# A change to a kernel

A Trainium2 kernel in Tile. Each change is traced through the code before it is run; then its result is given, and at the end why.

## The inputs

From the reference program:

~~~python
kernel_name = 'mk_xattn_ffn_d1_seqx_r4_f78b94'
~~~

The reference program's inputs, by name, type and shape:

~~~text
x: float32 [4, 512, 256]
ctx_1024: float32 [4, 1024, 256]
mask_BxS2_ik0: int32 [4, 1024]
L0_xattn_w_q: float32 [256, 256]
L0_xattn_w_k: float32 [256, 256]
L0_xattn_w_v: float32 [256, 256]
L0_xattn_w_o: float32 [256, 256]
L0_ffn_ln1_weight: float32 [256]
L0_ffn_ln1_bias: float32 [256]
L0_ffn_ln2_weight: float32 [256]
L0_ffn_ln2_bias: float32 [256]
L0_ffn_qkv_weight: float32 [384, 256]
L0_ffn_proj_weight: float32 [256, 256]
L0_ffn_router_weight: float32 [8, 256]
L0_ffn_moe_w1: float32 [8, 256, 512]
L0_ffn_moe_w2: float32 [8, 512, 256]
~~~

## The kernel

This version passes the check below. Parts that the changes do not touch are left out, as marked.

~~~python
from contextlib import ExitStack
import concourse.bass as bass
import concourse.tile as tile
from concourse import mybir
from concourse._compat import with_exitstack
F32 = mybir.dt.float32
I32 = mybir.dt.int32
AF = mybir.ActivationFunctionType
ALU = mybir.AluOpType
AX = mybir.AxisListType
PSUM = bass.MemoryType.PSUM
ENGINE = mybir.EngineType
P = 128
B, S, SK, D = 4, 512, 1024, 256
H, DK, KVH, REP = 16, 16, 4, 4
E, F = 8, 512
NQT = S // P
NKC = SK // P
NC = H // 4
KC = D // P
M = B * NC
EPS = 1e-5
SCALE = 0.25
# ... lines 24 to 33 stand in the diff
C_FOLD = C_ROPE + SK
C_ID = C_FOLD + P
# ... lines 36 to 42 left out
class Plan:
    def __init__(self):
        self.pieces = []
    def add(self, cost, first, last, f, *args, behind=None, lag=1, also=None):
        waits = [(n, l) for n, l in ((behind, lag), (also, 1)) if n is not None]
        self.pieces.append([cost, first, last, f, args, waits, None])
        return len(self.pieces) - 1
    def chain(self, first, last, pieces, behind=None):
        slack = last - first - sum(lag for _, lag, _, _ in pieces)
        at = first
        for n, (cost, lag, f, args) in enumerate(pieces):
            at += lag
            behind = self.add(
                cost, at, at + max(slack * (n + 1) // len(pieces), 0), f, *args, behind=behind, lag=lag
            )
        return behind
    def spread(self, start, end):
        steps = {T: [] for T in range(start, end)}
        left = sorted(range(len(self.pieces)), key=lambda n: (self.pieces[n][2], n))
        for T in range(start, end):
# ... lines 63 to 67 left out
            for n in list(left):
                cost, first, last, f, args, waits, _ = self.pieces[n]
                done = [(self.pieces[k][6], lag) for k, lag in waits]
# ... lines 71 to 76 left out
        assert not left, [self.pieces[n] for n in left]
# ... lines 78 to 100 left out
):
    nc = tc.nc
    keep = ctx.enter_context(tc.tile_pool(name="keep", bufs=1))
    k2 = ctx.enter_context(tc.tile_pool(name="k2", bufs=2))
    k3 = ctx.enter_context(tc.tile_pool(name="k3", bufs=3))
    psw = ctx.enter_context(tc.tile_pool(name="psw", bufs=4, space=PSUM))
    pss = ctx.enter_context(tc.tile_pool(name="pss", bufs=3, space=PSUM))
    pso = ctx.enter_context(tc.tile_pool(name="pso", bufs=1, space=PSUM))
    def bank(name):
        return psw.tile([P, 512], F32, tag="w", name=name)
    ident = keep.tile([P, P], F32, name="ident")
    rank = keep.tile([P, E], F32, name="rank")
    xt = keep.tile([P, B, NQT, D], F32, name="xt")
    wo_sb = keep.tile([P, KC, D], F32, name="wo_sb")
    qkv_sb = keep.tile([P, KC, 384], F32, name="qkv_sb")
    proj_sb = keep.tile([P, KC, D], F32, name="proj_sb")
# ... lines 117 to 122 stand in the diff
        nc.gpsimd.tensor_tensor(r, v, power.to_broadcast([P, n]), ALU.pow)
        return r
# ... lines 125 to 129 left out
    def statistics(src, n, tag, name):
        st = k2.tile([P, n, 6], F32, tag=f"st{tag}", name=f"st{name}")
        mv = k2.tile([P, n, 2], F32, tag=f"mv{tag}", name=f"mv{name}")
# ... lines 133 to 136 left out
    def transposed(dst, src, name, weight=None):
        ps = bank(name)
# ... lines 139 to 159 left out
        for _, count in pattern:
# ... lines 161 to 166 left out
    table = tc.dram_tile([E * TOKENS, ROW], F32, name="table")
    filled, scattered, padded = [], [], []
# ... lines 169 to 176 left out
        before = named["before"] = keep.tile([P, P], F32, name="before")
# ... lines 178 to 200 left out
    def after(inst, others):
        for o in others:
            tc.add_manual_dep(
                inst.ins,
                o.ins.name,
                mybir.DependencyInfo(mybir.DependencyClass.Sync, mybir.DependencyReason.DATA),
                reason="rows of a table",
            )
    keys, values, norms = {}, {}, {}
    HALF = 2 * H
    def norms_of(b):
        mv = statistics(lambda i: xt[:, b, i, :], NQT, "n", f"n{b}")
# ... lines 213 to 218 left out
        norms[b] = mv, flat, power_of(flat, 2 * NQT, "n", f"n{b}")
    def norms_end(b):
        mv, flat, r = norms[b]
        newton(flat, r, 2 * NQT, "n", f"n{b}")
        both = k2.tile([P, NQT], F32, tag="both", name=f"both{b}")
# ... lines 224 to 230 stand in the diff
            return k2.tile([P, B - 1, HALF, DK], F32, tag="pr", name=name, bufs=1)
# ... lines 232 to 250 stand in the diff
        yield
        if h == 0:
            keys[b] = keep.tile([P, NQT, KVH * DK], F32, tag=f"keys{b}", name=f"keys{b}")
            values[b] = keep.tile([P, NQT, KVH * DK], F32, tag=f"values{b}", name=f"values{b}")
        q = k2.tile([P, 2, D], F32, tag="q", name=f"q{n}", bufs=1)
        for i in range(2):
            ps = bank(f"psq{n}_{i}")
            for c in range(KC):
                nc.tensor.matmul(
                    ps[:, :384],
                    hT[:, c, i * P : (i + 1) * P],
                    qkv_sb[:, c, :],
                    start=(c == 0),
# ... lines 264 to 271 stand in the diff
                kv[j][:, t0 : t0 + 2, :]
                .rearrange("p t (k d) -> p (t k) d", d=DK)
# ... lines 274 to 276 left out
        def grouped(x):
            return x.rearrange("p (k r) d -> p k r d", r=REP)
        if b == 0:
            yield
            yield
            yield
            at = k2.tile([P, HALF, DK], F32, tag="at", name=f"at{n}", bufs=1)
            nc.gpsimd.tensor_copy(grouped(at), of_batch(values, 0))
# ... lines 285 to 291 stand in the diff
                    grouped(pr[:, j]),
                    grouped(q.rearrange("p i (h d) -> p (i h) d", d=DK)),
                    of_batch(keys, j),
# ... lines 295 to 300 stand in the diff
            over = [P, b + 1, HALF]
# ... lines 302 to 307 stand in the diff
            nc.vector.reciprocal(top, top)
            nc.vector.tensor_tensor(sc, sc, top.unsqueeze(1).to_broadcast(over), ALU.mult)
            yield
            at = k2.tile([P, HALF, DK], F32, tag="at", name=f"at{n}", bufs=1)
# ... lines 312 to 318 stand in the diff
                    .unsqueeze(3)
# ... lines 320 to 328 stand in the diff
        yield
        h2 = k2.tile([P, 2, D], F32, tag="h2", name=f"h2{n}", bufs=1)
# ... lines 331 to 356 left out
        rows = k2.tile([P, 2, ROW], F32, tag="rows", name=f"rows{n}")
        for i in range(2):
            nc.vector.tensor_scalar(
# ... lines 360 to 365 stand in the diff
        ps = bank(f"psl{n}")
        for i in range(2):
            for c in range(KC):
# ... lines 369 to 376 left out
        lg = k2.tile(small, F32, tag="lg", name=f"lg{n}")
        m = k2.tile([P, 2, 1], F32, tag="m", name=f"m{n}")
# ... lines 379 to 384 stand in the diff
        nc.vector.reciprocal(m, m)
        nc.vector.tensor_tensor(lg, lg, m.to_broadcast(small), ALU.mult)
        cand = k2.tile(small, F32, tag="cand", name=f"cand{n}")
# ... lines 388 to 390 left out
        def largest(dst, src):
            nc.vector.tensor_reduce(m, src, AX.X, ALU.max)
            nc.vector.tensor_tensor(cand, src, m.to_broadcast(small), ALU.is_equal)
            nc.vector.tensor_tensor(cand, cand, ranks, ALU.mult)
# ... lines 395 to 400 stand in the diff
        nc.vector.tensor_tensor(chosen, picks[:, 0], picks[:, 1], ALU.add)
        nc.vector.tensor_tensor(rows[:, :, D : D + E], lg, chosen, ALU.mult)
# ... lines 403 to 408 stand in the diff
        nc.tensor.matmul(ps[:, E : 2 * E], before, chosen[:, 1, :], start=True, stop=False)
# ... lines 410 to 427 left out
        index = k2.tile([P, 2, 2], I32, tag="index", name=f"index{n}")
# ... lines 429 to 450 left out
        inst = nc.gpsimd.indirect_dma_start(
            out=table,
            out_offset=bass.IndirectOffsetOnAxis(ap=index, axis=0),
            in_=rows,
            in_offset=None,
            bounds_check=E * TOKENS - 1,
            oob_is_err=False,
        )
        tc.declare_no_dep(inst.ins, group=name, reason="each writes rows of its own")
# ... lines 460 to 463 left out
        spot = k2.tile(small, F32, tag="spot", name="spot", bufs=1)
        big = k2.tile(small, F32, tag="big", name="big", bufs=1)
        first = k2.tile(small, F32, tag="first", name="first", bufs=1)
# ... lines 467 to 473 left out
        index = k2.tile(small, I32, tag="pads", name="pads", bufs=1)
# ... lines 475 to 493 left out
    planned = {}
    def plan_list(pool, T, name, last):
        base, base0, count = named["base"], named["base0"], named["count"]
        n = pool.tile([P, E], F32, tag=f"ln{name}", name=f"ln{name}")
# ... lines 498 to 504 stand in the diff
            n.unsqueeze(2).to_broadcast(over),
# ... lines 506 to 512 left out
        end = pool.tile([P, 1], F32, tag=f"lend{name}", name=f"lend{name}")
# ... lines 514 to 525 left out
        hot = pool.tile([P, T, E], F32, tag=f"hot{T}", name=f"hot{name}")
# ... lines 527 to 546 left out
        at = pool.tile([P, 2, T], I32, tag=f"list{T}", name=f"list{name}")
        nc.vector.tensor_copy(at, sums)
        if last:
            valid = pool.tile([P, T], F32, tag="valid", name=f"valid{name}")
            nc.vector.tensor_scalar(valid, count[:, 0:T], end, None, ALU.is_le)
# ... lines 552 to 557 stand in the diff
    def divide(m):
        b, g = divmod(m, NC)
        if g == 0:
            on[b] = keep.tile([P, NQT, D], F32, tag="on", name=f"on{b}")
        ps = bank(f"psd{m}")
# ... lines 563 to 578 left out
    def project_o(b, t):
        h, i = divmod(t, 2)
        ps = bank(f"psp{b}_{t}")
# ... lines 582 to 589 left out
        nc.vector.tensor_tensor(xt[:, b, t, :], ps[:, 0:D], xt[:, b, t, :], ALU.add)
    halves = {(b, h): half(b, h) for b in range(B) for h in range(2)}
# ... lines 592 to 608 stand in the diff
            )
        nc.scalar.dma_start(out=ident, in_=consts[:, C_ID : C_ID + P])
        nc.scalar.dma_start(out=mask_sb, in_=mask.rearrange("b (k p) -> (b k) p", p=P))
# ... lines 612 to 626 left out
        for i, v in enumerate((ln1_w, ln1_b, ln2_w, ln2_b)):
# ... lines 628 to 640 stand in the diff
        kept = a1.tile([P, B * NKC], F32, name="kept")
# ... lines 642 to 648 stand in the diff
                ps[:, kc * 2 * DK : (kc + 1) * 2 * DK],
# ... lines 650 to 659 stand in the diff
            for i in range(2):
                engine.tensor_tensor(
                    r[:, :, i::2],
                    src[:, :, 1 - i :: 2],
                    over(f[:, DK + i : 2 * DK : 2]),
                    ALU.mult,
                )
# ... lines 667 to 673 stand in the diff
                kept[:, b * NKC : (b + 1) * NKC].unsqueeze(2).to_broadcast([P, NKC, 2 * DK]),
                ALU.mult,
# ... lines 676 to 679 left out
        def project_k(b, kc):
# ... lines 681 to 683 left out
            for c in range(KC):
                nc.tensor.matmul(
                    ps[:, 0:D],
                    context(b, kc, c),
                    wk_sb[:, c, :],
# ... lines 689 to 706 stand in the diff
                    spot[:, 4 * g : 4 * g + 4, :].rearrange("p j d -> p (j d)"),
# ... lines 708 to 714 stand in the diff
            for c in range(KC):
                nc.tensor.matmul(
                    ps[:, 0:D],
                    context(b, kc, c),
                    wv_sb[:, c, :],
                    start=(c == 0),
# ... lines 721 to 727 stand in the diff
            mv = statistics(lambda i: xt[:, b, i, :], NQT, "x", f"x{b}")
            v = k2.tile([P, NQT], F32, tag="vx", name=f"vx{b}")
            minus = k2.tile([P, NQT], F32, tag="minus", name=f"minus{b}")
# ... lines 731 to 733 left out
        def statistics_x_end(b):
            minus, v, r = xstat[b]
            newton(v, r, NQT, "x", f"x{b}")
# ... lines 737 to 743 stand in the diff
                engine.tensor_scalar(
                    xn[b, h][:, i, :],
                    xt[:, b, t, :],
                    minus[:, t : t + 1],
                    r[:, t : t + 1],
                    ALU.add,
# ... lines 750 to 761 stand in the diff
                    ps[:, 0:D],
                    xnT[b, h][:, c, i * P : (i + 1) * P],
                    wq_sb[:, c, :],
# ... lines 765 to 784 stand in the diff
                nc.vector.tensor_copy(q, ps)
            else:
                nc.scalar.copy(q, ps)
            (q2 if with_maximum else q1)[m] = q
        def maximum(m, c, j):
            b, g = divmod(m, NC)
            t, h = divmod(c, 2)
            if m not in mx:
                mx[m] = a2.tile([P, NQT, 4, 2], F32, tag="mx", name=f"mx{m}")
            rows = slice(32 * j, 32 * j + 32)
            ps = bank(f"psm{m}_{c}_{j}")
# ... lines 796 to 802 stand in the diff
            nc.vector.tensor_reduce(mx[m][:, t, j, h : h + 1], ps, AX.X, ALU.max)
# ... lines 804 to 818 stand in the diff
            )
            ex[m, kc, j] = a2.tile([P, S], F32, tag="ex", name=f"ex{m}_{kc}_{j}", bufs=8)
            nc.scalar.activation(ex[m, kc, j], ps, AF.Exp, scale=SCALE)
        def products(m, kc):
            b, g = divmod(m, NC)
            if kc == 0:
                av[m] = pso.tile([P, S], F32, tag="av", name=f"av{m}")
# ... lines 826 to 832 stand in the diff
                )
            if kc == NKC - 1:
                oraw[m] = k2.tile([P, S], F32, tag="oraw", name=f"oraw{m}", bufs=1)
                nc.scalar.copy(oraw[m], av[m])
# ... lines 837 to 842 left out
        plan = Plan()
        START, END = -AHEAD, 8 * M + 2
        divided = [plan.add(0.45, 8 * m + 9, 8 * m + 10, divide, m) for m in range(M)]
        for b in range(B):
            first = 32 * b - 32
            if b:
                turned = []
                for kc in range(NKC):
                    p = plan.add(
# ... lines 852 to 857 left out
                        also=turned[kc - KRING] if kc >= KRING else None,
                    )
                    turned.append(
                        plan.add(0.45, first, first + 6 + 11 * kc // 5, transpose_k, b, kc, behind=p, lag=2)
                    )
                p = plan.add(0, first + 1, first + 1, statistics_x, b)
                p = plan.add(0, first + 3, first + 3, statistics_x_end, b, behind=p)
                for h in range(2):
                    p = plan.add(0, first + 4, first + 10 + 3 * h, normalize_x, b, h, behind=p)
                    p = plan.add(0.45, first, first + 12 + 3 * h, transpose_x, b, h, behind=p, lag=2)
                    for t in (2 * h, 2 * h + 1):
                        p = plan.add(0.86, first, first + 13 + 3 * h + t % 2, project_q, b, t, behind=p)
            for kc in range(NKC):
                start = max(32 * b - 32 - 2 + kc if kc < 4 else 32 * b - 6 + kc - 4, START + 1)
                p = plan.add(0.86, start, 32 * b + kc - 2, project_v, b, kc)
                if kc == 3 and b + 1 < B:
                    plan.add(0, start, 32 * b + 2, load_ctx, b + 1, 1, behind=p, lag=0)
                if kc == 7 and b + 2 < B:
# ... lines 876 to 879 left out
            for h in range(2):
                q = plan.add(0.45, 32 * b + 34, 32 * b + 36 + h, transpose_o, b, h, behind=p)
                for t in (2 * h, 2 * h + 1):
# ... lines 883 to 894 stand in the diff
        for m in range(M):
            if m:
                plan.add(0.45, 8 * m - AHEAD - 7, 8 * m - AHEAD - 1, transpose_q, m, False)
# ... lines 898 to 900 left out
        for e in range(E):
            plan.add(0, 2 + 5 * e, 2 + 5 * e, fill, e)
# ... lines 903 to 912 stand in the diff
                project_k(0, kc)
# ... lines 914 to 918 left out
            if kc >= 2:
                transpose_k(0, kc - 2)
        for h in range(2):
            normalize_x(0, h)
        for h in range(2):
# ... lines 924 to 992 stand in the diff
            nc.tensor.matmul(
                ps,
                xT_of[k][:, c, :],
                w1_sb[:, bass.ds(where + c * F, F)],
# ... lines 997 to 1012 stand in the diff
                ps,
                hT_of[k][:, f * P : (f + 1) * P],
                w2_sb[:, bass.ds(weights_of[k] + f * D, D)],
# ... lines 1016 to 1063 stand in the diff
            yield
            for t in (2 * h, 2 * h + 1):
                project_o(B - 1, t)
            yield
        going = []
# ... lines 1069 to 1075 stand in the diff
                if next(g, StopIteration) is StopIteration:
                    going.remove(g)
# ... lines 1078 to 1092 stand in the diff
            n += 1
        else:
# ... lines 1095 to 1148 left out
def kernel(**inputs):
# ... lines 1150 to 1154 left out
    for name, a in _laid_out(inputs).items():
        a = np.ascontiguousarray(a)
        arrays[f"in_{name}_dram"] = a
        args.append(
            nc.dram_tensor(
# ... lines 1160 to 1162 left out
    args.append(nc.dram_tensor("out_0_dram", (B, S, D), F32, kind="ExternalOutput").ap())
# ... lines 1164 to 1167 left out
~~~

## The check

Each version is built for the chip and then run in the instruction-level simulator with its race detector on. The run must end, and the outputs must be finite and agree with the reference within bounds. A version can fail by a data race, a semaphore race, a deadlock, NaN or inf, wrong values, a read of memory that it has not written, or a refusal by the build. The simulator fills memory that was never written with NaN and refuses most reads of bytes that still belong to an earlier tile. Tile gives a tile its slot at its first write; tiles of one tag take their slots in the order in which the code first writes them, while other ready work may be reordered; a deadlock over slots is found when the kernel is built. The race detector takes semaphore waits and drains, with what follows from them, as order. Queue order serves between TensorE's matmuls and transposes, except in the row-tile case below; on another engine it does not order a compute instruction's write after an earlier compute instruction's read, whatever the distance. It also counts as data races, when nothing orders them, two engines on one PSUM bank and 32-partition quadrant, reads included; two matmuls from different row tiles of one tiling mode into one bank and quadrant; and two Pool instructions in which different Q7 cores both read or both write the same 16 partitions, the cores being counted from each operand's start partition. A wait on an engine's compute instruction covers its earlier compute instructions. Most reads of SBUF or PSUM bytes last written under another tensor's name are refused, padding included.

## Change 1, to the kernel above

~~~diff
--- before.py
+++ after.py
@@ -24,10 +24,12 @@
 MASKED = -40000.0
 AHEAD = 10
 VRING = 12
+KRING = 3
 ROW = D + E + 1
 TOKENS = B * S
 FAR = 1.0e6
 FIRST, SECOND = 9, 17
+SHARED = 2 * E * KC * F + FIRST * ROW + 2 * D + 2 * S + 3 * D
 LISTS = (FIRST, SECOND - FIRST, 39 - SECOND)
 ORDERED = {ENGINE.PE, ENGINE.Activation, ENGINE.DVE, ENGINE.Pool, ENGINE.SP}
 C_ROPE = 0
@@ -117,6 +119,35 @@
     router_sb = keep.tile([P, KC, E], F32, name="router_sb")
     ln_sb = keep.tile([P, 4, KC], F32, name="ln_sb")
     power = keep.tile([P, 1], F32, name="power")
+    shared = keep.tile([P, SHARED], F32, name="shared")
+    given = [0]
+    def part(n, size):
+        at = [given[0] + size * i for i in range(n)]
+        given[0] += n * size
+        return [shared[:, a : a + size] for a in at]
+    WEIGHTS = E * KC * F
+    SLOT = H * 2 * DK
+    [kT_even] = part(1, NC * SK)
+    ctx_ring = part(3, KC * 512)
+    w_ring = part(3, KC * D)
+    kaug_ring = part(KRING, SLOT)
+    [qaug_even] = part(1, NQT * SLOT)
+    vaug_last = part(VRING - NKC, SLOT)
+    [xn_all], [xnT_all] = part(1, 2 * D), part(1, 2 * D)
+    ra_ring, rb_ring = part(2, D), part(2, D)
+    assert given[0] == 2 * WEIGHTS
+    w1_sb, w2_sb = shared[:, 0:WEIGHTS], shared[:, WEIGHTS : 2 * WEIGHTS]
+    [rows_a] = part(1, FIRST * ROW)
+    qaug_odd = rows_a[:, 0 : NQT * SLOT]
+    ks_ring = xTe_ring = part(2, D)
+    q1_ring = h_ring = part(2, S)
+    y_ring = part(3, D)
+    kfac_ring, fac_all = y_ring[0:2], y_ring[2]
+    assert given[0] == SHARED
+    turns = {}
+    def turn(ring):
+        n = turns[id(ring)] = turns.get(id(ring), -1) + 1
+        return ring[n % len(ring)]
     nc.gpsimd.memset(power, -0.5)
     def power_of(v, n, tag, name):
         r = k2.tile([P, n], F32, tag=f"r{tag}", name=f"r{name}")
@@ -224,7 +255,9 @@
         back = k2.tile([P, NQT], F32, tag="back", name=f"back{b}")
         nc.vector.tensor_tensor(both, r[:, 0:NQT], r[:, NQT:], ALU.mult)
         nc.vector.tensor_tensor(back, flat[:, NQT:], r[:, NQT:], ALU.mult)
-        norms[b] = mv, both, back
+        minus = k2.tile([P, NQT], F32, tag="minus2", name=f"minus2{b}")
+        nc.vector.scalar_tensor_tensor(minus, mv[:, :, 0], -1.0, both, ALU.mult, ALU.mult)
+        norms[b] = mv, both, back, minus
     late = {}
     def products_of(name, b):
         if b < B - 1:
@@ -232,19 +265,33 @@
         return late["pool"].tile([P, B, HALF, DK], F32, tag="prlast", name=name)
     def half(b, h):
         n = f"{b}_{h}"
+        last = b == B - 1
+        def pause(n=1):
+            return range(n if last else 0)
         if h == 0:
             norms_of(b)
         yield
+        for _ in pause(2):
+            yield
         if h == 0:
             norms_end(b)
-        mv, both, back = norms[b]
+        mv, both, back, minus = norms[b]
         t0 = 2 * h
         hn = k2.tile([P, 2, D], F32, tag="hn", name=f"hn{n}")
         for i in range(2):
             t = t0 + i
-            nc.vector.tensor_scalar(
-                hn[:, i, :], xt[:, b, t, :], mv[:, t, 0:1], both[:, t : t + 1], ALU.subtract, ALU.mult
-            )
+            if last:
+                nc.scalar.activation(
+                    hn[:, i, :],
+                    xt[:, b, t, :],
+                    AF.Identity,
+                    bias=minus[:, t : t + 1],
+                    scale=both[:, t : t + 1],
+                )
+            else:
+                nc.vector.tensor_scalar(
+                    hn[:, i, :], xt[:, b, t, :], mv[:, t, 0:1], both[:, t : t + 1], ALU.subtract, ALU.mult
+                )
         yield
         hT = wide(f"hT{n}")
         transposed(hT, lambda i: hn[:, i, :], f"psh{n}", 0)
@@ -264,8 +311,9 @@
                     stop=(c == KC - 1),
                 )
             nc.scalar.copy(q[:, i, :], ps[:, :D])
-            nc.vector.tensor_copy(keys[b][:, t0 + i, :], ps[:, D : D + KVH * DK])
-            nc.vector.tensor_copy(values[b][:, t0 + i, :], ps[:, D + KVH * DK : 384])
+            copy = nc.scalar.copy if last else nc.vector.tensor_copy
+            copy(keys[b][:, t0 + i, :], ps[:, D : D + KVH * DK])
+            copy(values[b][:, t0 + i, :], ps[:, D + KVH * DK : 384])
             yield
         def of_batch(kv, j):
             return (
@@ -285,7 +333,7 @@
             yield
         else:
             def engine(j):
-                return nc.vector if b == B - 1 and j % 2 else nc.gpsimd
+                return nc.vector if b >= 2 and j % 2 else nc.gpsimd
             pr = products_of(f"pr{n}", b)
             for j in range(b + 1):
                 engine(j).tensor_tensor(
@@ -295,6 +343,8 @@
                     ALU.mult,
                 )
             yield
+            for _ in pause():
+                yield
             sc = k2.tile([P, B, HALF], F32, tag="sc", name=f"sc{n}")[:, 0 : b + 1, :]
             top = k2.tile([P, HALF], F32, tag="top", name=f"top{n}")
             by_head = sc.rearrange("p j n -> p n j")
@@ -302,6 +352,8 @@
             nc.vector.tensor_reduce(sc, pr[:, 0 : b + 1], AX.X, ALU.add)
             nc.vector.tensor_reduce(top, by_head, AX.X, ALU.max)
             nc.vector.tensor_tensor(sc, sc, top.unsqueeze(1).to_broadcast(over), ALU.subtract)
+            for _ in pause(2):
+                yield
             nc.scalar.activation(sc, sc, AF.Exp, scale=SCALE)
             yield
             nc.vector.tensor_reduce(top, by_head, AX.X, ALU.add)
@@ -312,7 +364,7 @@
             pr = products_of(f"pv{n}", b)
             for j in range(b + 1):
                 engine(j).tensor_tensor(
-                    grouped(pr[:, j] if j else at),
+                    grouped(pr[:, j] if j or last else at),
                     of_batch(values, j),
                     sc[:, j, :]
                     .rearrange("p (k r) -> p k r", r=REP)
@@ -320,9 +372,20 @@
                     .to_broadcast([P, 2 * KVH, REP, DK]),
                     ALU.mult,
                 )
-            for j in range(1, b + 1):
-                (nc.vector if b == B - 1 else nc.gpsimd).tensor_tensor(at, at, pr[:, j], ALU.add)
-            yield
+            if last:
+                for _ in pause():
+                    yield
+                nc.vector.tensor_reduce(
+                    at.rearrange("p n d -> p (n d)"),
+                    pr.rearrange("p j n d -> p (n d) j"),
+                    AX.X,
+                    ALU.add,
+                )
+            for j in range(1, 1 if last else b + 1):
+                (nc.vector if b == 2 else nc.gpsimd).tensor_tensor(at, at, pr[:, j], ALU.add)
+            yield
+            for _ in pause(2):
+                yield
         aT = wide(f"aT{n}")
         rows_of = at.rearrange("p (i h) d -> p i (h d)", i=2)
         transposed(aT, lambda i: rows_of[:, i, :], f"psa{n}")
@@ -360,6 +423,8 @@
                 rows[:, i, 0:D], h2[:, i, :], mv2[:, i, 0:1], r[:, i : i + 1], ALU.subtract, ALU.mult
             )
         yield
+        for _ in pause():
+            yield
         xT = wide(f"xT{n}")
         transposed(xT, lambda i: rows[:, i, :], f"psx{n}", 2)
         yield
@@ -379,6 +444,8 @@
         lgs = ps[:, 0 : 2 * E].rearrange("p (i e) -> p i e", e=E)
         nc.vector.tensor_reduce(m, lgs, AX.X, ALU.max)
         nc.vector.tensor_tensor(lg, lgs, m.to_broadcast(small), ALU.subtract)
+        for _ in pause():
+            yield
         nc.scalar.activation(lg, lg, AF.Exp)
         yield
         nc.vector.tensor_reduce(m, lg, AX.X, ALU.add)
@@ -395,6 +462,8 @@
             nc.vector.tensor_reduce(m, cand, AX.X, ALU.max)
             nc.vector.tensor_tensor(dst, cand, m.to_broadcast(small), ALU.is_equal)
         largest(picks[:, 0], lg)
+        for _ in pause():
+            yield
         nc.vector.scalar_tensor_tensor(left, picks[:, 0], -2.0, lg, ALU.mult, ALU.add)
         largest(picks[:, 1], left)
         chosen = k2.tile(small, F32, tag="chosen", name=f"chosen{n}")
@@ -403,6 +472,8 @@
         token = named["token"]
         nc.gpsimd.tensor_copy(rows[:, :, D + E], token[:, NQT * b + t0 : NQT * b + t0 + 2])
         yield
+        for _ in pause():
+            yield
         base, before, ones = named["base"], named["before"], named["ones"]
         ps = bank(f"psr{n}")
         nc.tensor.matmul(ps[:, 0:E], before, chosen[:, 0, :], start=True, stop=True)
@@ -498,7 +569,7 @@
         nc.vector.tensor_tensor(n, base, base0, ALU.subtract)
         if last:
             nc.vector.tensor_scalar(n, n, float(P - 1), None, ALU.add)
-        ge = pool.tile([P, E, TOKENS // P], F32, tag=f"ge{name}", name=f"ge{name}")
+        ge = k2.tile([P, E, TOKENS // P], F32, tag="sc", name=f"ge{name}")
         over = [P, E, TOKENS // P]
         nc.vector.tensor_tensor(
             ge,
@@ -552,6 +623,38 @@
             nc.vector.tensor_tensor(hot, hot, valid.unsqueeze(2).to_broadcast(over), ALU.mult)
         planned[name] = hot, at
         yield
+    tiles, lists, gate, number = [], {}, {}, {}
+    def memory_of(name, what, shape, kind):
+        return (keep if name == "a" else late["pool"]).tile(
+            shape, kind, tag=f"{what}{name}", name=f"{what}{name}"
+        )
+    def load_list(name, T, memory):
+        hot, at = planned[name]
+        rows = memory.rearrange("p (t w) -> p t w", w=ROW)
+        first, end = {"a": (0, 16), "b": (16, 24), "c": (24, 32)}[name]
+        for i in range(T):
+            row = nc.sync.value_load(at[0:1, 0, i : i + 1], min_val=0, max_val=E * TOKENS - P)
+            inst = nc.sync.dma_start(out=rows[:, i, :], in_=table[bass.ds(row, P), :])
+            if i == 0:
+                after(inst, scattered[first:end])
+            tiles.append((name, i, rows[:, i, :], at[0:1, 1, i : i + 1]))
+        gate[name] = memory_of(name, "gate", [P, T, 1], F32)
+        number[name] = memory_of(name, "number", [P, T, 1], I32)
+        lists[name] = rows, hot
+    def gates(name, i0, i1):
+        rows, hot = lists[name]
+        of = slice(i0, i1)
+        g8 = k2.tile([P, 9, E], F32, tag="g8", name=f"g8{name}{i0}", bufs=1)[:, 0 : i1 - i0, :]
+        nc.vector.tensor_tensor(g8, rows[:, of, D : D + E], hot[:, of, :], ALU.mult)
+        nc.vector.tensor_reduce(gate[name][:, of, 0], g8, AX.X, ALU.add)
+        nc.vector.tensor_copy(number[name][:, of, 0], rows[:, of, D + E])
+    def load_weights(e):
+        n = KC * F
+        for w_sb, source, width in ((w1_sb, moe_w1, F), (w2_sb, moe_w2, D)):
+            nc.sync.dma_start(
+                out=w_sb[:, e * n : (e + 1) * n].rearrange("p (c f) -> p c f", f=width),
+                in_=source[e].rearrange("(c p) f -> p c f", p=P),
+            )
     tc_order = tc.manual_schedule(engines=ORDERED)
     ctx.enter_context(tc_order)
     on, onT, oraw = {}, {}, {}
@@ -592,17 +695,18 @@
     with ExitStack() as actx:
         a1 = actx.enter_context(tc.tile_pool(name="a1", bufs=1))
         a2 = actx.enter_context(tc.tile_pool(name="a2", bufs=2))
-        wk_sb = a1.tile([P, KC, D], F32, name="wk_sb")
-        wq_sb = a1.tile([P, KC, D], F32, name="wq_sb")
-        wv_sb = a1.tile([P, KC, D], F32, name="wv_sb")
-        mask_sb = a1.tile([B * NKC, P], I32, name="mask_sb")
-        kT = a1.tile([P, 2, NC, SK], F32, name="kT")
-        rope = kT[0 : 2 * DK, 1, 0, :]
-        wkp = kT[:, 1, 1, :].rearrange("p (c g m) -> p c g m", c=KC, g=NC)
-        wqp = kT[:, 1, 2, :].rearrange("p (c g m) -> p c g m", c=KC, g=NC)
+        wk_sb, wq_sb, wv_sb = (w.rearrange("p (c m) -> p c m", c=KC) for w in w_ring)
+        mask_sb = xn_all[0 : B * NKC, 0:P].bitcast(I32)
+        kT = [
+            kT_even.rearrange("p (g m) -> p g m", g=NC),
+            a1.tile([P, NC, SK], F32, name="kT_odd"),
+        ]
+        rope = kT[1][0 : 2 * DK, 0, :]
+        wkp = kT[1][:, 1, :].rearrange("p (c g m) -> p c g m", c=KC, g=NC)
+        wqp = kT[1][:, 2, :].rearrange("p (c g m) -> p c g m", c=KC, g=NC)
         ctx_sb = {}
         def load_ctx(b, h):
-            ctx_sb[b, h] = a1.tile([P, KC, 512], F32, tag="ctx", name=f"ctx{b}_{h}", bufs=3)
+            ctx_sb[b, h] = turn(ctx_ring).rearrange("p (c s) -> p c s", c=KC)
             nc.sync.dma_start(
                 out=ctx_sb[b, h],
                 in_=ctxT[b].rearrange("(c p) s -> p c s", p=P)[:, :, h * 512 : (h + 1) * 512],
@@ -628,13 +732,18 @@
             nc.sync.dma_start(out=ln_sb[:, i, :], in_=v.rearrange("(c p) -> p c", p=P))
         nc.sync.dma_start(out=proj_sb, in_=proj_w.rearrange("(c p) m -> p c m", p=P))
         nc.sync.dma_start(out=router_sb, in_=router_w.rearrange("(c p) m -> p c m", p=P))
-        KRING = 3
-        kaug = a1.tile([P, KRING, H, 2 * DK], F32, name="kaug")
-        vaug = a1.tile([P, VRING, H, 2 * DK], F32, name="vaug")
-        qaug = a1.tile([P, 2, NQT, H, 2 * DK], F32, name="qaug")
-        nc.gpsimd.memset(kaug[:, :, :, DK:], 0.0)
-        nc.gpsimd.memset(kaug[:, :, :, DK : DK + 1], 1.0)
-        keep_ = a1.tile([B * NKC, P], F32, name="keep_")
+        def heads(x):
+            return x.rearrange("p (h d) -> p h d", d=2 * DK)
+        vaug_first = a1.tile([P, NKC, SLOT], F32, name="vaug")
+        kaug = [heads(x) for x in kaug_ring]
+        vaug = [heads(vaug_first[:, k, :]) for k in range(NKC)] + [heads(x) for x in vaug_last]
+        qaug = [
+            x.rearrange("p (t h d) -> p t h d", t=NQT, d=2 * DK) for x in (qaug_even, qaug_odd)
+        ]
+        for x in kaug:
+            nc.gpsimd.memset(x[:, :, DK:], 0.0)
+            nc.gpsimd.memset(x[:, :, DK : DK + 1], 1.0)
+        keep_ = xn_all[0 : B * NKC, P : 2 * P]
         nc.vector.tensor_scalar(keep_, mask_sb, 0.0, None, ALU.not_equal)
         ps = bank("psmask")
         nc.tensor.transpose(ps[:, 0 : B * NKC], keep_, ident[0 : B * NKC, 0 : B * NKC])
@@ -642,7 +751,7 @@
         nc.vector.tensor_copy(kept, ps[:, 0 : B * NKC])
         lost = a1.tile([P, B * NKC], F32, name="lost")
         nc.vector.tensor_scalar(lost, kept, 0.0, MASKED, ALU.is_equal, ALU.mult)
-        fac = a1.tile([P, NKC, 2 * DK], F32, name="fac")
+        fac = fac_all.rearrange("p (k d) -> p k d", d=2 * DK)
         ps = bank("psfac")
         for kc in range(NKC):
             nc.tensor.transpose(
@@ -650,10 +759,10 @@
                 rope[:, kc * P : (kc + 1) * P],
                 ident[0 : 2 * DK, 0 : 2 * DK],
             )
-        nc.vector.tensor_copy(fac.rearrange("p k d -> p (k d)"), ps[:, 0 : NKC * 2 * DK])
-        def rotate(engine, dst, src, f, name):
-            a = a2.tile([P, H, DK], F32, tag="ra", name=f"ra{name}")
-            r = a2.tile([P, H, DK], F32, tag="rb", name=f"rb{name}")
+        nc.vector.tensor_copy(fac_all, ps[:, 0 : NKC * 2 * DK])
+        def rotate(engine, dst, src, f):
+            a = turn(ra_ring).rearrange("p (h d) -> p h d", d=DK)
+            r = turn(rb_ring).rearrange("p (h d) -> p h d", d=DK)
             def over(x):
                 return x.unsqueeze(1).to_broadcast([P, H, x.shape[-1]])
             engine.tensor_tensor(a, src, over(f[:, 0:DK]), ALU.mult)
@@ -667,7 +776,7 @@
             engine.tensor_tensor(dst, a, r, ALU.add)
         kfac, xn, xnT, xstat = {}, {}, {}, {}
         def mask_batch(b):
-            kfac[b] = a2.tile([P, NKC, 2 * DK], F32, tag="kfac", name=f"kfac{b}")
+            kfac[b] = turn(kfac_ring).rearrange("p (k d) -> p k d", d=2 * DK)
             nc.gpsimd.tensor_tensor(
                 kfac[b],
                 fac,
@@ -689,18 +798,18 @@
                     start=(c == 0),
                     stop=(c == KC - 1),
                 )
-            ks = a2.tile([P, H, DK], F32, tag="ks", name=f"ks{b}_{kc}")
+            ks = turn(ks_ring).rearrange("p (h d) -> p h d", d=DK)
             nc.scalar.copy(ks, ps[:, 0:D].rearrange("p (h d) -> p h d", d=DK))
             n = b * NKC + kc
-            spot = kaug[:, n % KRING]
+            spot = kaug[n % KRING]
             engine = nc.vector if b == 0 and kc % 2 else nc.gpsimd
-            rotate(engine, spot[:, :, 0:DK], ks, kfac[b][:, kc, :], f"k{b}_{kc}")
+            rotate(engine, spot[:, :, 0:DK], ks, kfac[b][:, kc, :])
             engine.tensor_copy(
                 spot[:, :, DK + 1], lost[:, n : n + 1].to_broadcast([P, H])
             )
         def transpose_k(b, kc):
             ps = bank(f"pskt{b}_{kc}")
-            spot = kaug[:, (b * NKC + kc) % KRING]
+            spot = kaug[(b * NKC + kc) % KRING]
             for g in range(NC):
                 nc.tensor.transpose(
                     ps[:, g * P : (g + 1) * P],
@@ -708,7 +817,7 @@
                     ident,
                 )
             nc.scalar.copy(
-                kT[:, b % 2, :, kc * P : (kc + 1) * P], ps.rearrange("p (g m) -> p g m", m=P)
+                kT[b % 2][:, :, kc * P : (kc + 1) * P], ps.rearrange("p (g m) -> p g m", m=P)
             )
         def project_v(b, kc):
             ps = bank(f"psv{b}_{kc}")
@@ -721,7 +830,7 @@
                     stop=(c == KC - 1),
                 )
             nc.scalar.copy(
-                vaug[:, (b * NKC + kc) % VRING, :, 0:DK],
+                vaug[(b * NKC + kc) % VRING][:, :, 0:DK],
                 ps[:, 0:D].rearrange("p (h d) -> p h d", d=DK),
             )
         def statistics_x(b):
@@ -737,7 +846,7 @@
             xstat[b] = minus, r
         def normalize_x(b, h):
             minus, r = xstat[b]
-            xn[b, h] = a2.tile([P, 2, D], F32, tag="xn", name=f"xn{b}_{h}", bufs=1)
+            xn[b, h] = xn_all.rearrange("p (i d) -> p i d", d=D)
             for i in range(2):
                 t = 2 * h + i
                 engine = nc.vector if b == 0 else nc.gpsimd
@@ -750,12 +859,12 @@
                     ALU.mult,
                 )
         def transpose_x(b, h):
-            xnT[b, h] = a2.tile([P, KC, 2 * P], F32, tag="xnT", name=f"xnT{b}_{h}", bufs=1)
+            xnT[b, h] = xnT_all.rearrange("p (c m) -> p c m", c=KC)
             transposed(xnT[b, h], lambda i: xn[b, h][:, i, :], f"psx{b}_{h}")
         def project_q(b, t):
             h, i = divmod(t, 2)
             if t == 0:
-                nc.gpsimd.memset(qaug[:, b % 2, :, :, DK : DK + 1], 0.0)
+                nc.gpsimd.memset(qaug[b % 2][:, :, :, DK : DK + 1], 0.0)
             ps = bank(f"psq{b}_{t}")
             for c in range(KC):
                 nc.tensor.matmul(
@@ -765,20 +874,20 @@
                     start=(c == 0),
                     stop=(c == KC - 1),
                 )
-            qs = a2.tile([P, H, DK], F32, tag="ks", name=f"qs{b}_{t}")
+            qs = turn(ks_ring).rearrange("p (h d) -> p h d", d=DK)
             nc.scalar.copy(qs, ps[:, 0:D].rearrange("p (h d) -> p h d", d=DK))
             engine = nc.vector if b == 0 and t % 2 else nc.gpsimd
-            rotate(engine, qaug[:, b % 2, t, :, 0:DK], qs, fac[:, t, :], f"q{b}_{t}")
+            rotate(engine, qaug[b % 2][:, t, :, 0:DK], qs, fac[:, t, :])
         q1, q2, mx, av, ex = {}, {}, {}, {}, {}
         def transpose_q(m, with_maximum):
             b, g = divmod(m, NC)
             name = f"qt{1 + with_maximum}_{m}"
-            q = a2.tile([P, S], F32, tag=f"q{1 + with_maximum}", name=name)
+            q = a2.tile([P, S], F32, tag="q2", name=name) if with_maximum else turn(q1_ring)
             ps = bank(f"ps{name}")
             for t in range(NQT):
                 nc.tensor.transpose(
                     ps[:, t * P : (t + 1) * P],
-                    qaug[:, b % 2, t, 4 * g : 4 * g + 4, :].rearrange("p j d -> p (j d)"),
+                    qaug[b % 2][:, t, 4 * g : 4 * g + 4, :].rearrange("p j d -> p (j d)"),
                     ident,
                 )
             if with_maximum:
@@ -796,7 +905,7 @@
             nc.tensor.matmul(
                 ps,
                 q1[m][rows, t * P : (t + 1) * P],
-                kT[rows, b % 2, g, h * 512 : (h + 1) * 512],
+                kT[b % 2][rows, g, h * 512 : (h + 1) * 512],
                 start=True,
                 stop=True,
             )
@@ -804,15 +913,16 @@
         def maxima_done(m):
             b, g = divmod(m, NC)
             nc.vector.tensor_reduce(
-                qaug[:, b % 2, :, 4 * g : 4 * g + 4, DK], mx[m], AX.X, ALU.max, negate=True
-            )
-        def numerators(m, kc, j):
+                qaug[b % 2][:, :, 4 * g : 4 * g + 4, DK], mx[m], AX.X, ALU.max, negate=True
+            )
+        def numerators(m, kc, j, own=True):
             b, g = divmod(m, NC)
             rows = slice(32 * j, 32 * j + 32)
-            ps = pss.tile([P, 512], F32, tag="s", name=f"pss{m}_{kc}_{j}")
+            name = f"pss{m}_{kc}_{j}"
+            ps = pss.tile([P, 512], F32, tag="s", name=name) if own else bank(name)
             nc.tensor.matmul(
                 ps,
-                kT[rows, b % 2, g, kc * P : (kc + 1) * P],
+                kT[b % 2][rows, g, kc * P : (kc + 1) * P],
                 q2[m][rows, :],
                 start=True,
                 stop=True,
@@ -826,7 +936,7 @@
             for j in range(4):
                 nc.tensor.matmul(
                     av[m][32 * j : 32 * j + 32, :],
-                    vaug[:, (b * NKC + kc) % VRING, 4 * g + j, :],
+                    vaug[(b * NKC + kc) % VRING][:, 4 * g + j, :],
                     ex.pop((m, kc, j)),
                     start=(kc == 0),
                     stop=(kc == NKC - 1),
@@ -883,12 +993,13 @@
                     p = plan.add(0.86, 32 * b + 35, 32 * b + 38 + h, project_o, b, t, behind=q)
             if b + 1 < B:
                 for h in range(2):
-                    start = 32 * b + 40 + 4 * h
+                    start = 32 * b + (40 if b < 2 else 39) + 4 * h
                     parts = PARTS[:-2] + PADS + PARTS[-2:] if b + h == 0 else PARTS
                     parts = [(cost, lag, next, (halves[b, h], None)) for cost, lag in parts]
-                    if b == 2:
-                        parts = parts[: 17 - 4 * h]
-                    p = plan.chain(start, start + (28 if b < 2 else 20), parts, behind=p)
+                    if b == 2 and h == 1:
+                        parts = parts[:-3]
+                    last = start + 28 if b < 2 else END - 2 + h
+                    p = plan.chain(start, last, parts, behind=p)
                     p = None
                     if b == 1 and h == 1:
                         lists_due = len(plan.pieces) - 1
@@ -903,10 +1014,13 @@
         first_list = plan_list(keep, FIRST, "a", False)
         p = lists_due
         for n in range(3):
-            p = plan.add(0, START, END - 2, next, first_list, None, behind=p)
+            p = plan.add(0, START, END - 10, next, first_list, None, behind=p)
+        p = plan.add(0, 8 * M - 8, END - 1, load_list, "a", FIRST, rows_a, behind=p)
+        for e in range(E):
+            plan.add(0, 8 * M - 30 + 2 * e, 8 * M - 29 + 2 * e, load_weights, e)
         steps = plan.spread(START, END)
-        nc.gpsimd.memset(qaug[:, 0, :, :, DK:], 0.0)
-        nc.gpsimd.memset(qaug[:, 0, :, :, DK + 1 : DK + 2], 1.0)
+        nc.gpsimd.memset(qaug[0][:, :, :, DK:], 0.0)
+        nc.gpsimd.memset(qaug[0][:, :, :, DK + 1 : DK + 2], 1.0)
         compact(wk_sb, wkp)
         for kc in range(NKC + 2):
             if kc < NKC:
@@ -924,69 +1038,54 @@
             transpose_x(0, h)
         for t in range(NQT):
             project_q(0, t)
-        nc.gpsimd.memset(vaug[:, :, :, DK:], 1.0)
-        nc.gpsimd.memset(qaug[:, 1, :, :, DK:], 0.0)
-        nc.gpsimd.memset(qaug[:, 1, :, :, DK + 1 : DK + 2], 1.0)
+        for v in vaug:
+            nc.gpsimd.memset(v[:, :, DK:], 1.0)
+        nc.gpsimd.memset(qaug[1][:, :, :, DK:], 0.0)
+        nc.gpsimd.memset(qaug[1][:, :, :, DK + 1 : DK + 2], 1.0)
         transpose_q(0, False)
         for T in range(START, END):
             n, kc = divmod(T, 8)
             m, c = divmod(T + AHEAD, 8)
-            for half_ in range(2):
+            if m >= M:
+                for j in range(4):
+                    if n < M:
+                        numerators(n, kc, j, own=j < 2)
+                if T - 1 < 8 * M:
+                    products(*divmod(T - 1, 8))
+            for half_ in range(2 if m < M else 0):
                 for i in range(2):
-                    if m < M and T >= 0:
+                    if T >= 0:
                         maximum(m, c, 2 * i + half_)
-                    if m < M and T < 0 and half_ == 0:
+                    if T < 0 and half_ == 0:
                         maximum(m, c, 2 * i)
                         maximum(m, c, 2 * i + 1)
-                    if 0 <= n < M:
+                    if n >= 0:
                         numerators(n, kc, 2 * i + 1 - half_)
-                if half_ == 0 and 0 <= T - 1 < 8 * M:
+                if half_ == 0 and T >= 1:
                     products(*divmod(T - 1, 8))
             if m < M and c == 7:
                 maxima_done(m)
             for f, args in steps.get(T, ()):
                 f(*args)
     epool = ctx.enter_context(tc.tile_pool(name="experts", bufs=1))
-    e2 = ctx.enter_context(tc.tile_pool(name="experts2", bufs=2))
     late["pool"] = epool
-    w1_sb = epool.tile([P, E * KC * F], F32, name="w1_sb")
-    w2_sb = epool.tile([P, E * (F // P) * D], F32, name="w2_sb")
-    def load_weights(w_sb, source, width):
-        for e in range(E):
-            n = KC * F
-            nc.sync.dma_start(
-                out=w_sb[:, e * n : (e + 1) * n].rearrange("p (c f) -> p c f", f=width),
-                in_=source[e].rearrange("(c p) f -> p c f", p=P),
-            )
-    load_weights(w1_sb, moe_w1, F)
-    tiles = []
-    def load_tiles(hot, at, T, scatters):
-        for i in range(T):
-            k = len(tiles)
-            row = nc.sync.value_load(at[0:1, 0, i : i + 1], min_val=0, max_val=E * TOKENS - P)
-            x = epool.tile([P, ROW], F32, tag="rowsin", name=f"rowsin{k}", bufs=LISTS[2])
-            inst = nc.sync.dma_start(out=x, in_=table[bass.ds(row, P), :])
-            if i == 0:
-                after(inst, scatters)
-            tiles.append((x, hot[:, i, :], at[0:1, 1, i : i + 1]))
     xT_of, weights_of, h_of, hT_of = {}, {}, {}, {}
     def expert_x(k):
-        x = tiles[k][0]
+        name, i, x, _ = tiles[k]
         ps = bank(f"psxe{k}")
         for c in range(KC):
             nc.tensor.transpose(ps[:, c * P : (c + 1) * P], x[:, c * P : (c + 1) * P], ident)
-        xT_of[k] = e2.tile([P, KC, P], F32, tag="xTe", name=f"xTe{k}")
+        xT_of[k] = turn(xTe_ring).rearrange("p (c m) -> p c m", c=KC)
         for c in range(KC):
-            nc.vector.tensor_scalar(
+            nc.scalar.activation(
                 xT_of[k][:, c, :],
                 ps[:, c * P : (c + 1) * P],
-                ln_sb[:, 2, c : c + 1],
-                ln_sb[:, 3, c : c + 1],
-                ALU.mult,
-                ALU.add,
+                AF.Identity,
+                bias=ln_sb[:, 3, c : c + 1],
+                scale=ln_sb[:, 2, c : c + 1],
             )
     def expert_up(k):
-        where = nc.tensor.value_load(tiles[k][2], min_val=0, max_val=(E - 1) * KC * F)
+        where = nc.tensor.value_load(tiles[k][3], min_val=0, max_val=(E - 1) * KC * F)
         weights_of[k] = where
         ps = pss.tile([P, F], F32, tag="s", name=f"psu{k}")
         for c in range(KC):
@@ -997,16 +1096,16 @@
                 start=(c == 0),
                 stop=(c == KC - 1),
             )
-        h_of[k] = e2.tile([P, F], F32, tag="h", name=f"h{k}")
+        h_of[k] = turn(h_ring)
         nc.scalar.activation(h_of[k], ps, AF.Gelu_apprx_tanh)
     def expert_h(k):
         ps = pss.tile([P, F], F32, tag="s", name=f"psg{k}")
         for f in range(F // P):
             nc.tensor.transpose(ps[:, f * P : (f + 1) * P], h_of[k][:, f * P : (f + 1) * P], ident)
-        hT_of[k] = e2.tile([P, F], F32, tag="hTe", name=f"hTe{k}")
-        nc.vector.tensor_copy(hT_of[k], ps)
+        hT_of[k] = epool.tile([P, F], F32, tag="hTe", name=f"hTe{k}", bufs=2)
+        nc.scalar.copy(hT_of[k], ps)
     def expert_down(k):
-        x, hot, _ = tiles[k]
+        name, i, _, _ = tiles[k]
         ps = pso.tile([P, 512], F32, tag="av", name=f"psy{k}")[:, 0:D]
         for f in range(F // P):
             nc.tensor.matmul(
@@ -1016,48 +1115,34 @@
                 start=(f == 0),
                 stop=(f == F // P - 1),
             )
-        g8 = e2.tile([P, E], F32, tag="g8", name=f"g8_{k}")
-        g = e2.tile([P, 1], F32, tag="g1", name=f"g1_{k}")
-        number = e2.tile([P, 1], I32, tag="number", name=f"number{k}")
-        nc.vector.tensor_tensor(g8, x[:, D : D + E], hot, ALU.mult)
-        nc.vector.tensor_reduce(g, g8, AX.X, ALU.add)
-        nc.vector.tensor_copy(number, x[:, D + E : D + E + 1])
-        y = e2.tile([P, D], F32, tag="y", name=f"y{k}")
-        nc.vector.tensor_scalar(y, ps, g, None, ALU.mult)
+        y = turn(y_ring)
+        nc.scalar.activation(y, ps, AF.Copy, scale=gate[name][:, i, :])
         nc.gpsimd.indirect_dma_start(
             out=out.rearrange("b s d -> (b s) d"),
-            out_offset=bass.IndirectOffsetOnAxis(ap=number, axis=0),
+            out_offset=bass.IndirectOffsetOnAxis(ap=number[name][:, i, :], axis=0),
             in_=y,
             in_offset=None,
             bounds_check=TOKENS - 1,
             oob_is_err=True,
             compute_op=ALU.add,
         )
-    slots = []
+    ENDS = {"a": (FIRST,), "b": (LISTS[1],), "c": (2, 6, 14, LISTS[2])}
     def expert_slot(n, between=lambda: None):
-        for f, k in ((expert_x, n), (expert_up, n - 1), (expert_h, n - 2), (expert_down, n - 3)):
+        for f, k in ((expert_h, n - 2), (expert_up, n - 1), (expert_x, n), (expert_down, n - 3)):
             if 0 <= k < len(tiles):
                 f(k)
-            if f in (expert_up, expert_down):
+                name, i = tiles[k][0:2]
+                starts = (0,) + ENDS[name]
+                if f is expert_up and i in starts:
+                    gates(name, i, starts[starts.index(i) + 1])
+            if f is not expert_h:
                 between()
-    done_scatters = [0]
-    def load_list(name, T):
-        load_tiles(*planned[name], T, scattered[done_scatters[0] :])
-        done_scatters[0] = len(scattered)
-    n_first = 4 * 4
-    load_tiles(*planned["a"], FIRST, scattered[:n_first])
-    load_weights(w2_sb, moe_w2, D)
     def second():
-        first, other = halves[2, 0], halves[2, 1]
-        going = [first, other]
-        while going:
-            for g in list(going):
-                if next(g, StopIteration) is StopIteration:
-                    going.remove(g)
+        for _ in halves[2, 1]:
             yield
         for _ in plan_list(epool, LISTS[1], "b", False):
             yield
-        load_tiles(*planned["b"], LISTS[1], scattered[n_first : n_first + 8])
+        load_list("b", LISTS[1], epool.tile([P, LISTS[1] * ROW], F32, name="rows_b"))
     def third():
         for h in range(2):
             transpose_o(B - 1, h)
@@ -1069,7 +1154,7 @@
         waiting = [halves[B - 1, h] for h in range(2)]
         n = 0
         while waiting or going:
-            if waiting and n % 3 == 0:
+            if waiting and n % 6 == 0:
                 going.append(waiting.pop(0))
             n += 1
             for g in list(going):
@@ -1078,15 +1163,13 @@
             yield
         for _ in plan_list(epool, LISTS[2], "c", True):
             yield
-        load_tiles(*planned["c"], LISTS[2], scattered[n_first + 8 :])
+        load_list("c", LISTS[2], epool.tile([P, LISTS[2] * ROW], F32, name="rows_c"))
     behind = [third(), second()]
     def between():
         for g in list(behind):
             if next(g, StopIteration) is StopIteration:
                 behind.remove(g)
     n = 0
-    between()
-    between()
     while behind or n < len(tiles) + 3:
         if n < len(tiles) or not behind:
             expert_slot(n, between)
~~~

### Trace

1. The hunks in order.
 - Constants: `KRING`, `SHARED`.
 - One `keep` tile `shared`, cut by `part` into views; `turn` rotates a ring.
 - `norms_end`: adds `minus2`. `half`: `pause` yields for the last batch, some DVE work moved to ACT, a `tensor_reduce` over `pr` for the sum.
 - `plan_list`: `ge` moves to tag "sc" of `k2`.
 - New `load_list`, `gates`, `load_weights` over `tiles`, `gate`, `number`.
 - Attention setup: `wk_sb`, `wq_sb`, `wv_sb`, `mask_sb`, `keep_`, even `kT`, `ctx_sb`, `kaug`, `qaug`, part of `vaug`, `fac`, `kfac`, `xn`, `xnT`, `ks`, `ra`, `rb` and `q1` become views of `shared`.
 - `numerators`: takes `own`, so some use `psw` banks.
 - Plan: chain ends, `load_list` of "a" and eight `load_weights` pieces.
 - Main loop: the tail for `m >= M` is split off.
 - Experts: PSUM evacuations move to ACT, `y` to a ring, gates to groups; `second` and `third` are shortened.

2. Layout of `shared`. `WEIGHTS` = 8*2*512 = 8192 and `SLOT` = 512. In floats: `kT_even` 0-4095, ctx ring 4096-7167, w ring 7168-8703, kaug 8704-10239, `qaug_even` 10240-12287, `vaug_last` (4 slots) 12288-14335, `xn_all` 14336-14847, `xnT_all` 14848-15359, ra 15360-15871, rb 15872-16383. The sum is 16384, so `assert given[0] == 2 * WEIGHTS` holds. Then 2385 + 512 + 1024 + 768 follow, which is exactly `SHARED`. All views carry one tensor name, so reads under a foreign name do not arise inside it.

3. Does `turn` mix rings? `id(ring)` is the key, and the ring lists stay bound to names in the function, so ids are not reused. `ks_ring` and `xTe_ring` are the same list, used in separate phases. `kfac_ring` is a new list over `y_ring[0:2]`, and `fac_all` is the third piece; `y` is written only by `expert_down`, after attention. This closes.

4. Can `load_weights` overwrite live attention data? M = 16, 8M = 128; expert e is placed from T = 98 + 2e.
 - Expert 0 writes w1 0-1023 (`kT_even`, last read for batch 2 by T = 95) and w2 8192-9215, which is `wv_sb` (8192-8703) and kaug slot 0.
 - `project_v(3, 7)` has start 93 and last 101, so its deadline lies beyond T = 98. Whether it is placed before 98 depends on the budget in `spread`, which is left out. This stays possible, not shown.
 - Expert 4 (T = 106) reaches ctx slot 0 and `vaug_last`. Batch 3 uses n = 24..31, n % 12 = 0..7, which are `vaug_first`; the ctx deadline is 101. Closed.
 - Experts 6 and 7 (T = 110, 112) reach xn, xnT, ra and rb, whose last plan deadlines for batch 3 are about T = 81. Closed.

5. Does `rows_a` overwrite `qaug_odd` too soon? `load_list` "a" starts at T = 120. `maxima_done(15)` runs at T + 10 = 127, T = 117, and `q2` of m = 15 must exist for `numerators(15, 0, j)` at the top of T = 120, before that trip's steps. The write therefore follows the reads in program order.

6. `mask_sb` and `keep_` lie in `xn_all` columns 0:128 and 128:256, rows 0:32. `keep_` is transposed into `psmask` and copied to `kept` before any `normalize_x`. The `bitcast(I32)` keeps 4-byte elements. Closed.

7. `xn` and `xnT` lost their tile allocation. Before: `a2.tile([P, 2, D], F32, tag="xn", ..., bufs=1)`, one distinct tile per (b, h). The second tile's first write had to wait until the slot was released by the first one's readers, even readers written later in the code. Now: `xn[b, h] = xn_all.rearrange(...)` and `xnT[b, h] = xnT_all.rearrange(...)`, the same bytes for every (b, h). Is each half consumed before the next overwrites it?
 - Planned batches: normalize h = 0, transpose, project_q t = 0, 1, then `p` of the last project_q is the `behind` of normalize h = 1. Safe.
 - Batch 0, outside the plan, is written as `for h in range(2): normalize_x(0, h)`, then `for h in range(2): transpose_x(0, h)`, then `for t in range(NQT): project_q(0, t)`.

8. That order run by hand:
 - `normalize_x(0, 0)`: rows t = 0, 1 into 14336-14847.
 - `normalize_x(0, 1)`: rows t = 2, 3 into the same 14336-14847.
 - `transpose_x(0, 0)`: reads `xn[0, 0]`, now t = 2, 3, into 14848-15359.
 - `transpose_x(0, 1)`: reads the same bytes and writes the same values to the same place.
 - `project_q(0, 0)`, h = 0, i = 0: reads `xnT[0, 0][:, c, 0:128]`, the t = 2 rows. `project_q(0, 1)` gets t = 3; `project_q(0, 2)` and `(0, 3)` get t = 2 and t = 3, as intended.
 Dependencies inside one tile follow program order: the second normalize is a WAW over the first, and the transposes are RAW on the last writer. Tile orders them fully, so no race is reported; it enforces the wrong content. No printed line re-normalizes between.

9. Consequence: `qaug[0]` slots 0 and 1 hold queries projected from the rows of slots 2 and 3, so the first 256 positions of batch 0 attend with queries made from other positions' rows. `maximum` and `numerators` take the same finite data, so nothing becomes NaN. The result passes `divide`, `project_o` and the residual `xt`, then the later attention and routing.

10. Remaining places, briefly. The moved evacuations put ACT on PSUM reads with `[P, 1]` fp32 bias and scale, which ScalarE accepts by the Trainium skill's ScalarE: Activation LUTs page. `numerators(own=False)` takes whole `psw` banks, so it shares no live bank. The last-batch `pr` slot 0 is written because of `j or last`, before the reduce. `gates` reads at most 9 rows, and the groups for "c" are 2, 4, 8 and 8. No refusal is shown.

11. Forecast: the fault of steps 7 to 9 is certain on every schedule, since it lies in program order, and it is silent to the race detector. The `wv_sb` question of step 4 would also give wrong values, but is only possible. The build and run should end with finite outputs that miss the reference in batch 0.

Verdict before the run: it gives wrong values (chance of passing: 5 in 100).

### Result

The version deadlocked.

~~~text
DeadlockException: Deadlock detected!
Tile pr3_1_7243 (needed by I-7245, InstTensorTensor from kernel.py::339) is waiting for a slot of tag 'prlast' of pool 'experts' (bufs=1); all of that tag's slots are held by pv3_0_7238.
If the tiles on a line above must be live at the same time, raise bufs= for their tag or give some of them another tag.
  line 1247, in kernel: with tile.TileContext(nc) as tc:
~~~

## Trying a fix

The message says pr3_1 waits at line 339 for the one slot of prlast, held by pv3_0. Each round of third() steps half(3, 0), then half(3, 1). By the printed yields, with none likely in lines left out, segments 7 and 9 of a last half write and reduce pr; segment 13 writes pv, and the new pause moves its tensor_reduce to segment 14. With n % 6, round 13 writes pv3_0, then pr3_1, before the reduce of round 14. DVE keeps code order, so neither proceeds. A repair must place pr3_1 behind that reduce: a distance of 7 does, keeping the pauses; 3 would overlap both sc tiles. Steps 7 to 9 hold, so batch 0 must finish each half. For step 4, load_weights waits for the last project_v.

~~~diff
--- before.py
+++ after.py
@@ -980,5 +980,5 @@
             for kc in range(NKC):
                 start = max(32 * b - 32 - 2 + kc if kc < 4 else 32 * b - 6 + kc - 4, START + 1)
-                p = plan.add(0.86, start, 32 * b + kc - 2, project_v, b, kc)
+                p = projected = plan.add(0.86, start, 32 * b + kc - 2, project_v, b, kc)
                 if kc == 3 and b + 1 < B:
                     plan.add(0, start, 32 * b + 2, load_ctx, b + 1, 1, behind=p, lag=0)
@@ -1018,5 +1018,5 @@
         p = plan.add(0, 8 * M - 8, END - 1, load_list, "a", FIRST, rows_a, behind=p)
         for e in range(E):
-            plan.add(0, 8 * M - 30 + 2 * e, 8 * M - 29 + 2 * e, load_weights, e)
+            plan.add(0, 8 * M - 30 + 2 * e, 8 * M - 29 + 2 * e, load_weights, e, behind=projected)
         steps = plan.spread(START, END)
         nc.gpsimd.memset(qaug[0][:, :, :, DK:], 0.0)
@@ -1035,8 +1035,7 @@
         for h in range(2):
             normalize_x(0, h)
-        for h in range(2):
             transpose_x(0, h)
-        for t in range(NQT):
-            project_q(0, t)
+            for t in (2 * h, 2 * h + 1):
+                project_q(0, t)
         for v in vaug:
             nc.gpsimd.memset(v[:, :, DK:], 1.0)
@@ -1155,5 +1154,5 @@
         n = 0
         while waiting or going:
-            if waiting and n % 6 == 0:
+            if waiting and n % 7 == 0:
                 going.append(waiting.pop(0))
             n += 1
~~~

At distance 7, round 14 first reduces pv3_0 and then writes pr3_1; the sc, q and at lifetimes of the two halves stay apart. Batch 0 now consumes xn_all and xnT_all before rewriting them. No space is added. The wait on projected changes nothing if project_v(3, 7) is placed before T = 98. Risks are unseen yields, the left-out placing rule of spread, and faults in the expert phase that the deadlock hid. Chance of passing: 66 in 100.

The patched version passed the check.

The check accepts the patch: it cures the deadlock. It gives up one round of overlap between the last two halves. "A repair must place pr3_1 behind that reduce" is false: a second slot of prlast would also break the wait, if SBUF has room for it, which the printed text does not show. A distance of 3 would put pr3_1 in round 10, before pv3_0, and the overlap of two sc tiles is no bar by itself, since k2 has bufs=2. The load_weights wait guesses at the left-out placing rule of spread and, like the batch 0 hunk, was not tested alone; the patched version was not run on a chip.

## Why change 1 failed

By the stated check, a tile takes its slot at its first write; Tile gives the slot back only after the last access. Where the tag has only that one slot, a write to the waiting tile that stands before that access in the code of the same engine, one in `ORDERED`, can never start. Here `engine(j)` puts the products of pr3_1 with odd `j` on DVE, before the `tensor_reduce` of pv3_0 on DVE. Before the change, `n % 3` put both segments in round 8, but half 0 issued its products and adds together, with no yield between.

On a chip. The build stops while the instructions are being ordered, so no program exists and nothing reaches a chip.

The trace in hindsight. No step visited the `prlast` tag. Step 1 listed the "`pause` yields for the last batch", but step 10 checked only that "The last-batch `pr` slot 0 is written because of `j or last`, before the reduce". It did not ask what the other half issues at the yield between them, though `tag="prlast"`, the pool's `bufs=1` and `n % 6 == 0` were printed.

Step 11's "The build and run should end" is false. So is step 10's "No refusal is shown", since the printed lines lead to this one. Step 1 says that `second` and `third` "are shortened"; for `third` that is false, since its diff only changes `n % 3` to `n % 6` and the loading of the list.

The overwrite of `xn_all` in steps 7 to 9 follows from the printed order, but the deadlock came first and no run showed its values. The patched version does not have it: `transpose_x(0, h)` and its two `project_q` calls follow each `normalize_x(0, h)` inside one loop. The layout numbers in step 2 recount correctly. Step 4 left `wv_sb` open; the pass does not settle it, since the patch also added a wait there.

To carry over. When a change adds a yield between the first write and the last access of a tile, and interleaved generators share its tag, count the rounds to see how many tiles of the tag would be live at once. If there are more than its slots, look for a write to the waiting tile that stands, on an engine kept in program order, before the last access of a tile that holds a slot, or before work that this access waits for.
